# A change to a kernel

A Trainium2 kernel in raw Bass. Each change is traced through the code before it is run; then its result is given, and at the end why.

## The inputs

From the reference program:

~~~python
kernel_name = 'mk_decoder_preln_d1_seqx_r8_2ab441'
~~~

The reference program's inputs, by name, type and shape:

~~~text
x: float32 [4, 256, 128]
ctx_1024: float32 [4, 256, 128]
L0_attn_W_qkv: float32 [3072, 128]
L0_attn_b_qkv: float32 [3072]
L0_attn_W_o: float32 [128, 1024]
L0_attn_b_o: float32 [128]
L0_xattn_Wq: float32 [128, 128]
L0_xattn_bq: float32 [128]
L0_xattn_Wk: float32 [128, 128]
L0_xattn_bk: float32 [128]
L0_xattn_Wv: float32 [128, 128]
L0_xattn_bv: float32 [128]
L0_xattn_Wo: float32 [128, 128]
L0_xattn_bo: float32 [128]
L0_ffn_Wr: float32 [128, 8]
L0_ffn_br: float32 [8]
L0_ffn_W1: float32 [8, 128, 512]
L0_ffn_b1: float32 [8, 512]
L0_ffn_W2: float32 [8, 512, 128]
L0_ffn_b2: float32 [8, 128]
~~~

## The kernel

This version passes the check below. Parts that the changes do not touch are left out, as marked.

~~~python
from contextlib import ExitStack
import concourse.bass as bass
from concourse import mybir
F32 = mybir.dt.float32
F32R = mybir.dt.float32r
BF16 = mybir.dt.bfloat16
U32 = mybir.dt.uint32
ALU = mybir.AluOpType
ACT = mybir.ActivationFunctionType
AX = mybir.AxisListType.X
P = 128
B, S, D = 4, 256, 128
NT = B * S // P
TPB = S // P
H, E1 = 16, 64
HP = H // 2
DH = 8
NE, HID = 8, 512
NC = HID // P
EPS_LN, EPS_RMS = 1e-5, 1.1920929e-07
MASKED = -1.0e38
WARM_UP = 13
PARTS_Q = (0, 0, 0, 1, 1, 2)
PARTS_K = (0, 1, 2, 0, 1, 0)
MAX_ROW = DH * len(PARTS_Q)
LAST = D - 1
LOW = 32
LAST_HALF = NE // 2
DT, ST = TPB, NT - TPB
PAIRS = 2 * ST * P
CAP = 256
SPARE = PAIRS // (CAP + 1)
NS = NE + SPARE
ROW = D + 4
ORDER = tuple(range(NE // 2)) + tuple(j for i in range(SPARE) for j in ((NE + i, NE // 2 + i) if i < NE // 2 else (NE + i,)))
# ... lines 36 to 42 stand in the diff
    if value > 0:
        eng.wait_ge(sem, value)
def decoder_layer(nc, x, ctx_in, w_qkv, b_qkv, w_o, b_o, wq, bq, wk, bk, wv, bv, wo, bo,
                  wr, br, w1, b1, w2, b2, out):
    ctx = ExitStack()
    with ctx:
        def sb(name, shape, dt=F32):
            return ctx.enter_context(nc.sbuf_tensor(name, shape, dt))
        def sem(name):
            return ctx.enter_context(nc.semaphore(name))
        resid = sb("resid", [P, NT, D])
        def overlay(*layouts):
            made = []
            for n, layout in enumerate(layouts):
                kept = ctx if n == len(layouts) - 1 else ExitStack()
                made += [kept.enter_context(nc.sbuf_tensor(name, [P, cols], dt)) for name, cols, dt in layout]
# ... lines 59 to 66 stand in the diff
            [("wk_blk", 2048, F32), ("g_hi", 2048, F32R)], [("ctxT", 1024, F32), ("k_f", 1024, F32)],
            [("ovw", 4096, F32R)], [("q_mem1", 8192, BF16)])
        ovw = ovw[:, :].rearrange("p (r k n) -> p r k n", r=2, k=4)
        hid = [w[:, :].rearrange("p (c n) -> p c n", c=NC) for w in (hid_hi, hid_lo)]
        wk_blk = wk_mem[:, :].rearrange("p (hh n) -> p hh n", n=2 * D)
        q_mem = [q_mem0, q_mem1]
        q_st = [q_mem[b // 2][:, :].rearrange("p (r g n) -> p r g n", r=2, g=HP)[:, b % 2] for b in range(B)]
        px, w2_hi, g_lo, t_hi, t_lo = overlay(
            [("px", 4096, F32), ("w2_hi", 4096, F32R)],
            [("g_lo", 2048, F32R), ("t_hi", 3072, F32R), ("t_lo", 3072, F32R)])
        G = [w[:, :].rearrange("p (h n) -> p h n", n=D) for w in (g_hi, g_lo)]
        t_ring = [w[:, :].rearrange("p (h q) -> p h q", q=S) for w in (t_hi, t_lo)]
        yg = px[:, 0:PAIRS].rearrange("p (n d) -> p n d", d=D)
        px = px[:, :].rearrange("p (r n) -> p r n", r=2)
        wvT, v_sb, w1_hi = overlay([("wvT", 2048, F32R), ("v_sb", 2048, F32)], [("w1_hi", 4096, F32R)])
        wvT = wvT[:, :].rearrange("p (i n) -> p i n", i=2)
        v_sb = v_sb[:, :].rearrange("p (k n) -> p k n", k=2)
        p01, w1_lo, w2_lo, w1_raw, w2_raw = overlay(
            [("p01", H * S + H * P + HP * S, F32)], [("w1_lo", 4096, F32R), ("w2_lo", 4096, F32R)],
            [("w1_raw", 4096, F32), ("w2_raw", 4096, F32)])
        p0 = p01[:, 0:H * S].rearrange("p (h q) -> p h q", h=H)
        p1 = p01[:, H * S:H * S + H * P].rearrange("p (h q) -> p h q", h=H)
        zT = p01[:, H * S + H * P:].rearrange("p (c q) -> p c q", c=HP)
        wq_c = p01[:, 0:1024].rearrange("p (hh d) -> p hh d", d=D)
        wo_nat = p01[:, 6144:7168]
        ctx_nat = p01[:, 7168:8192].rearrange("p (t d) -> p t d", d=D)
        w1_p = [w[:, :].rearrange("p (e n) -> p e n", n=HID) for w in (w1_hi, w1_lo)]
        w2_p = [w[:, :].rearrange("p (n d) -> p n d", d=D) for w in (w2_hi, w2_lo)]
        w1_last = sb("w1_last", [P, LAST_HALF, HID])
        b_nat = sb("b_nat", [P, HP, 3])
        wgtT, yrow, woT = overlay([("wgtT", DT * P, F32R), ("yrow", 2 * CAP, F32)], [("woT", HP * D, F32)])
        yrow = yrow[:, :].rearrange("p (r n) -> p r n", r=2)
        woT = woT[:, :].rearrange("p (c d) -> p c d", d=D)
        n_parts, w1_late, nT, x_f = overlay([("n_parts", 2 * NT * P, F32R)], [("w1_late", LAST_HALF * HID, F32)], [("nT", NT * P, F32), ("x_f", 1024, F32)])
        last_halves = w1_last, w1_late[:, :].rearrange("p (e n) -> p e n", n=HID)
        n_parts = n_parts[:, :].rearrange("p (i n) -> p i n", i=2)
        x_f = x_f[:, :].rearrange("p (r n) -> p r n", r=2)
        negmax = sb("negmax", [P, 2, H])
        psums = sb("psums", [P, 2, H])
        rsum = sb("rsum", [P, 2, H])
        norm = sb("norm", [P, NT, D])
        stats = sb("stats", [P, NT, 6])
        mv = sb("mv", [P, 3, NT, 2])
        rstd = sb("rstd", [P, 3, NT])
        tmp8 = sb("tmp8", [P, 3, NT])
# ... lines 112 to 119 stand in the diff
        v_heads = v_pad[:, :, 0:(DH + 1) * H].rearrange("p t (h d) -> p t h d", d=DH + 1)
        n2T = sb("n2T", [P, S])
        q_f, q_r, q_part, x_lo = overlay([("q_f", S, F32), ("q_r", S, F32), ("q_part", 3 * S, BF16)],
                                         [("x_lo", 1024, F32R)])
        q_part = q_part[:, :].rearrange("p (i n) -> p i n", i=3)
        x_p = [w[:, :].rearrange("p (r n) -> p r n", r=2) for w in (x_hi, x_lo)]
        mneg = sb("mneg", [P, TPB, H])
        m_rest = sb("m_rest", [P, TPB, H])
        m_split = sb("m_split", [P, TPB, 2, 3, HP], BF16)
        m_part = sb("m_part", [3 * H, S], BF16)
        o_raw = sb("o_raw", [P, 4, S])
        k_r = o_raw[:, :, :].rearrange("p a n -> p (a n)")
        yT, y_dense = o_raw[:, 0:2, :], o_raw[:, 2, :]
        r_den = sb("r_den", [P, TPB, 16])
        o_n = sb("o_n", [P, TPB, D])
        oT = sb("oT", [P, S])
        wx = sb("wx", [P, 4, D])
        wqk = sb("wqk", [P, 2, D])
        bqk = sb("bqk", [P, 2])
        brow = sb("brow", [P, 3, D])
        wr_sb = sb("wr_sb", [P, NE])
        wr_last = sb("wr_last", [P, NE])
        b2_sb = sb("b2_sb", [P, D])
        pick_f = sb("pick_f", [P, NE])
        pick = sb("pick", [P, NE, P], F32R)
        ident = sb("ident", [P, P])
        ident_b = sb("ident_b", [P, P], BF16)
        mask = sb("mask", [P, 4, P], BF16)
        half = sb("half", [P, NT])
        score = sb("score", [P, NT, NE])
        top = sb("top", [P, NT, 8])
        top_i = sb("top_i", [P, NT, 8], U32)
        top_f = sb("top_f", [P, NT, 2])
        iota8 = sb("iota8", [P, NE])
        gate = sb("gate", [P, 4, NT])
# ... lines 155 to 157 left out
        xrow = sb("xrow", [P, ST, 2, ROW])
        pad = sb("pad", [P, ROW])
# ... lines 160 to 163 left out
        hots = [sb(f"hot{g}", [P, 2 * (t1 - t0) + 1, NE], BF16) for g, (t0, t1) in enumerate(ROUTED[:2])]
# ... lines 165 to 181 left out
        b2col = sb("b2col", [P, NS])
        xs = nc.dram_tensor("xs", [NS * CAP, ROW], F32, kind="Internal").ap()
        ys = nc.dram_tensor("ys", [PAIRS, D], F32, kind="Internal").ap()
        ps = ctx.enter_context(nc.psum_tensor("ps", [P, 8, 512], F32))
# ... lines 186 to 203 left out
        s_mv2, s_n2, s_xb2 = sem("s_mv2"), sem("s_n2"), sem("s_xb2")
        s_misc, s_misc_ev = sem("s_misc"), sem("s_misc_ev")
        s_qpart, s_qfree = sem("s_qpart"), sem("s_qfree")
        s_qst = [sem(f"s_qst{b}") for b in range(B)]
        s_mst = [sem(f"s_mst{b}") for b in range(B)]
        s_mx, s_mx_ev, s_msplit = sem("s_mx"), sem("s_mx_ev"), sem("s_msplit")
        s_st, s_px, s_pv, s_pv_ev = sem("s_st"), sem("s_px"), sem("s_pv"), sem("s_pv_ev")
        s_mv3, s_n3 = sem("s_mv3"), sem("s_n3")
        s_wdiff, s_wr = sem("s_wdiff"), sem("s_wr")
        s_wlast = [sem(f"s_wlast{i}") for i in range(2)]
        s_whi, s_wlo, s_w2hi, s_w2lo = sem("s_whi"), sem("s_wlo"), sem("s_w2hi"), sem("s_w2lo")
        s_pick, s_b2, s_zero = sem("s_pick"), sem("s_b2"), sem("s_zero")
        s_b1 = [sem(f"s_b1{i}") for i in range(2)]
        s_score, s_ed, s_wgt = sem("s_score"), sem("s_ed"), sem("s_wgt")
        s_gt, s_xf, s_xhi, s_xlo = sem("s_gt"), sem("s_xf"), sem("s_xhi"), sem("s_xlo")
        s_h, s_ha, s_hd, s_y = sem("s_h"), sem("s_ha"), sem("s_hd"), sem("s_y")
        s_yT = sem("s_yT")
        s_tab, s_init, s_copied, s_hot, s_pos, s_spare = (
            sem(n) for n in ("s_tab", "s_init", "s_copied", "s_hot", "s_pos", "s_spare"))
        s_xs, s_xr = sem("s_xs"), [sem(f"s_xr{i}") for i in range(3)]
        s_ovw = [sem(f"s_ovw{i}") for i in range(2)]
        s_b2T, s_yev, s_gate = sem("s_b2T"), sem("s_yev"), sem("s_gate")
        s_rank, s_rank_ev = sem("s_rank"), sem("s_rank_ev")
        s_ys = [sem(f"s_ys{i}") for i in range(2)]
        s_yg, s_sum = [sem(f"s_yg{i}") for i in range(B - 1)], sem("s_sum")
# ... lines 229 to 236 stand in the diff
            for (i, s0), ns in ((it, counts), (it2, counts2)):
                for s, n in enumerate(ns, s0):
# ... lines 239 to 244 stand in the diff
            1: [("T", 0, 4)],
            2: [("Z", -1, 2), ("T", 0, 5)],
            3: [("Z", -1, 3)],
            4: [("PJ", -1), ("T", 0, 6), ("T", 0, 7)],
            5: [("V", 0, 0)],
            6: [("n2T", -1), ("V", 0, 1), ("T", 1, 0)],
            7: [("T", 1, 1)],
            8: [("Z", 0, 0), ("T", 1, 2)],
            9: [("q", -1), ("Z", 0, 1)],
            10: [("T", 1, 3)],
        }
        slots = [[("T", 0, 0)], [("T", 0, 1)]]
        for b in range(B):
            at = {s: [(kind, b + db, *n) for kind, db, *n in units if 0 <= b + db < B] for s, units in BESIDE.items()}
            if b == 0:
                at = {s: [k for k in units if k not in (("T", 0, 4), ("T", 0, 5))] for s, units in at.items()}
                for s, u in zip((0, 1, 2, 2), range(2, 6)):
                    at.setdefault(s, []).append(("T", 0, u))
            for s in range(12):
                slot = [("S", b, s)]
                units = sorted(at.get(s, []), key=lambda k: IN_SLOT.index(k[0]))
                if b == 0 and s < 10:
                    units += [("P", 0, s)]
                maxima_now, turn = max_plan.get((b, s), ([], []))
                units = maxima_now[:1] + units + maxima_now[1:] + turn
                slots.append(slot + units)
        last = B - 1
        for b in range(B):
# ... lines 273 to 288 stand in the diff
                if b == 0:
                    slot += tail.get(g, [])
                if g in (2, 4, 6):
                    slot += [("CO", b, g // 2 - 1)]
                if g == 0 and 1 <= b < last:
                    slot += [("CO", b - 1, 3)]
                slot += maxima_now[1:2] + turn + (tail.get(g, []) if b else []) + maxima_now[2:] + more.get((b, g), [])
                slots.append(slot)
        x_units, i = [], 0
        while i < len(SEQ):
            n = 2 if SEQ[i + 1:i + 2] and SEQ[i + 1][0] == SEQ[i][0] else 1
            x_units.append(tuple(range(i, i + n)))
            i += n
        x_of = {i: (x, h) for x, tiles in enumerate(x_units) for h, i in enumerate(tiles)}
        x_kind = [SEQ[tiles[0]][0] for tiles in x_units]
        slots.append([("CO", last, 3), ("oq0", last), ("oT0", last), ("W2", 0, 5), ("oq1", last), ("oT1", last),
                      ("wo", last), ("W2", 0, 6), ("OV", 0), ("WU", 0)])
        beside = {(0, 1, "h"): [("W2", 0, 7)], (2, 0, "h"): [("NT", 2)], (2, 1, "h"): [("RT", 2)],
                  (3, 0, "h"): [("EX", 0)], (3, 1, "h"): [("GS", 0), ("EX", 1)], (4, 0, "h"): [("EX", 2)],
                  (4, 1, "h"): [("GT", 0)], (5, 1, "h"): [("WT", 0), ("GS", 1)]}
        y_done = {}
        for i in range(len(SEQ) + 1):
            slot = [("X", x) for x, tiles in enumerate(x_units) if x == i == 0 or x and tiles[0] == i + 1]
            for u in range(2):
                if i:
                    slot += [("Y", i - 1, u)]
# ... lines 315 to 321 left out
                    slot += [("H", i, u)]
                slot += beside.get((i, u, "h"), [])
            if i == NS + 2:
                slot += [("B2", 0)]
            slots.append(slot)
        slots.append([("YD", 0), ("YO", 0)])
        MISC = ("PJ", "n2T", "q", "mT", "oq0", "oT0", "oq1", "oT1", "wo", "NT", "RT", "WT", "BT", "YT", "YO")
        misc_at = {k: i for i, k in enumerate(k for slot in slots for k in slot if k[0] in MISC)}
        X_BANK, R_BANK = 6, 5
        ring = [k for slot in slots for k in slot if k[0] in "TVZ"]
        ring_bank = {k: 3 + i % 3 for i, k in enumerate(ring)}
        G_BANK, Y_BANK = (0, 1, 2, 7), {"D": 4, "S": 3}
        def score_bank(k):
            return k % 3
        def out_bank(m):
            return 3 + m % 2
        def hidden_bank(n):
            return (5, 1, 2, 0)[n % NC]
        def last_in(bank, users):
            return max((n for n, used in users if used == bank), default=-1)
        score_banks = [score_bank(k) for k in range(2 * HP * B)]
        hidden_banks = [hidden_bank(n) for n in range(2 * len(SEQ))]
        flat = [k for slot in slots for k in slot]
        max_bank, max_before, in_bank = {}, {}, {}
        z_all = flat.index(("Z", B - 1, 3))
        for at, key in enumerate(flat):
# ... lines 348 to 355 stand in the diff
        block = ctx.enter_context(nc.Block())
        def split(eng, step, dst, src, rest, done, before):
            eng.tensor_copy(dst[0], src).then_inc(done, 1)
            eng.wait_ge(done, before + 1)
            step(eng.tensor_tensor(rest, src, dst[0], ALU.subtract))
            eng.tensor_copy(dst[1], rest).then_inc(done, 1)
            eng.wait_ge(done, before + 2)
            eng.tensor_tensor(dst[2], rest, dst[1], ALU.subtract).then_inc(done, 1)
        def split_q(eng, step, b):
            eng.wait_ge(s_misc_ev, misc_at[("q", b)] + 1)
            if b >= 1:
                eng.wait_ge(s_qst[b - 1], 16 * 12)
            split(eng, step, [q_part[:, i, :] for i in range(3)], q_f[:, :], q_r[:, :], s_qpart, 3 * b)
        def load_qkv(eng, i):
            eng.dma_start(w_in[:, 768 * i:768 * (i + 1)].rearrange("p (hh n) -> p hh n", hh=2),
                          w_qkv.rearrange("(hh p c) d -> p hh (c d)", p=P, c=3)[:, 2 * i:2 * i + 2, :]
                          ).then_inc(s_w[i], 16)
        @block.sync
        def _(sp):
            for i in range(2):
                sp.dma_start(resid[:, 4 * i:4 * i + 4, :], x.rearrange(tiles, p=P)[:, 4 * i:4 * i + 4, :]
                             ).then_inc(s_x[i], 16)
            for i in (0, 2):
                load_qkv(sp, i)
            sp.dma_start(wo_nat, w_o).then_inc(s_wo, 16)
            sp.dma_start(ctx_nat, ctx_in.rearrange(tiles, p=P)).then_inc(s_ctx, 16)
            for i, w in enumerate((wq, wk, wv, wo)):
                sp.dma_start(wx[:, i, :], w).then_inc(s_wx, 16)
            with nc.allow_non_contiguous_dma(reason="128 biases, in the order of the permuted columns"):
                for i, v in enumerate((bq, bk)):
                    for par in range(2):
                        sp.dma_start(bqk[64 * par:64 * par + 64, i:i + 1],
                                      v[64 * par:64 * par + 64].rearrange("(g d) -> d g", d=DH)).then_inc(s_ffnb, 16)
            for i, v in enumerate((b_o, bv, bo)):
# ... lines 390 to 395 left out
            for par in range(2):
                for n, part in enumerate(PARTS_K):
                    r = 64 * par + DH * n
                    sp.dma_start(k_st[r:r + DH, :, :], k_part[64 * par:64 * par + 64, part, :]).then_inc(s_kst, 16)
            def stack_q(b):
                sp.wait_ge(s_qpart, 3 * (b + 1))
                sp.wait_ge(s_qfree, b // 2 + 1)
                for par in range(2):
                    for n, part in enumerate(PARTS_Q):
                        r = 64 * par + DH * n
                        sp.dma_start(q_st[b][r:r + DH, :, S * par:S * par + S],
                                     q_part[64 * par:64 * par + 64, part, :]
                                     ).then_inc(s_qst[b], 16)
            def stack_m(b):
                sp.wait_ge(s_misc_ev, misc_at[("mT", b)] + 1)
                for par in range(2):
                    r = 64 * par + MAX_ROW
                    sp.dma_start(q_st[b][r:r + 3, :, S * par:S * par + S], m_part[24 * par:24 * par + 24, :]
# ... lines 414 to 419 left out
            sp.dma_start(xs.rearrange("(n p) d -> p n d", p=P), pad[:, :].unsqueeze(1).to_broadcast([P, 2 * NS, ROW])
# ... lines 421 to 430 left out
            sp.wait_ge(s_misc, misc_at[("PJ", B - 1)] + 1)
# ... lines 432 to 457 left out
            for i, (n0, n1) in enumerate(XR_PARTS):
                sp.dma_start(xr[:, 2 * n0:2 * n1, :], xs.rearrange("(n p) d -> p n d", p=P)[:, 2 * n0:2 * n1, :]
                             ).then_inc(s_xr[i], 16)
            def spare_weights(o):
# ... lines 462 to 464 left out
                for k, w in enumerate((w1_hi, w1_lo, w2_hi, w2_lo)):
# ... lines 466 to 469 left out
            sp.wait_ge(s_st, 2 * HP * B)
# ... lines 471 to 473 left out
            for n in range(2):
                sp.wait_ge(s_ys[n], 32 * len(range(n, NS, 2)))
            for b in range(B - 1):
# ... lines 477 to 479 left out
            for b in range(B - 1):
# ... lines 481 to 484 left out
            sp.dma_start(out.rearrange(tiles, p=P)[:, ST:NT, :], resid[:, ST:NT, :]).then_inc(s_out, 16)
            sp.wait_ge(s_out, 16 * B)
        @block.gpsimd
        def _(pool):
# ... lines 489 to 532 left out
            pool.wait_ge(s_n1, NT)
            pool.wait_ge(s_wx, 112)
            pool.tensor_tensor(resid[:, :, :], resid[:, :, :],
                               brow[:, 0:1, :].to_broadcast([P, NT, D]), ALU.add).then_inc(s_xb, 1)
            pool.wait_ge(s_set_ev, KEYS_OUT)
            split(pool, step, [k_part[:, i, :] for i in range(3)], k_f[:, :], k_r, s_kpart, 0)
            pool.memset(q_mem0[:, :].bitcast(F32), 0.0).then_inc(s_qfree, 1)
# ... lines 540 to 550 left out
            def norm_3(b):
                if b == B - 1:
                    pool.wait_ge(s_misc, misc_at[("n2T", b)] + 1)
                    step(pool.memset(norm[:, ST:NT, LAST:D], 1.0))
# ... lines 555 to 588 left out
            def collect(j):
                pool.wait_ge(s_misc_ev, misc_at[("YT", j)] + 1)
                for h in range(2):
                    pool.indirect_dma_start(ys, bass.IndirectOffsetOnAxis(xr[:, 2 * ORDER[j] + h, D:D + 1].bitcast(U32), 0),
# ... lines 593 to 626 left out
            pool.wait_ge(s_t_lo, HP * B)
# ... lines 628 to 630 left out
            pool.wait_ge(s_misc, misc_at[("PJ", B - 1)] + 1)
# ... lines 632 to 666 left out
            for j in range(NS):
                collect(j)
            for b in range(B - 1):
                add_pairs(b)
        @block.tensor
        def _(pe):
# ... lines 673 to 699 left out
            def ring_free(key):
                k = ring.index(key)
                if k >= 3:
                    kind, b, i = ring[k - 3]
                    if kind == "T":
                        pe.wait_ge(s_t_lo, HP * b + i + 1)
# ... lines 706 to 709 left out
                return ps[:, ring_bank[key], :]
            def n_of(c0, n):
                return [n_parts[:, i, c0:c0 + n] for i in range(2)]
            def t_of(b, u):
                if b == 0:
                    pe.wait_ge(s_set_lo, 2 + u // 2)
                bank = ring_free(("T", b, u))
                for h in (2 * u, 2 * u + 1):
                    last = products(bank[:, S * (h % 2):S * (h % 2) + S], [g[:, h, :] for g in G], n_of(S * b, S))
                last.then_inc(s_t, 1)
            def prepare(n):
                bank = 6 + n % 2
# ... lines 722 to 731 left out
                cols = ps[:, bank, :].rearrange("p (c n) -> p c n", n=P)
# ... lines 733 to 739 left out
                for c in range(4):
# ... lines 741 to 747 left out
                    elif n < 8:
                        if c == 0:
                            last = pe.matmul(ps[:, bank, :], wqk[:, 1, :], ctxT[:, 512 * (n % 2):512 * (n % 2) + 512],
# ... lines 751 to 754 left out
            def scores(b, s):
                k = 12 * b + s
                ge(pe, s_exp, k - 2)
                bank = ps[:, k % 3, :]
                if s % 3 < 2:
                    u = HP * b + 2 * (s // 3) + s % 3
                    pe.wait_ge(s_t_lo, u + 1)
                    for a, t in ((0, 0), (1, 0), (0, 1)):
                        pe.matmul(bank, n_parts[:, a, S * b:S * b + P], t_ring[t][:, 2 * (u % 6):2 * (u % 6) + 2, :],
                                  start=(a + t == 0), stop=False)
                    pe.matmul(bank.rearrange("p (h q) -> p h q", h=2)[:, :, 0:P], ident_b[:, :], mask[:, 0:2, :],
                              start=False, stop=True).then_inc(s_sc, 1)
                else:
                    u = HP * b + 2 * (s // 3)
                    for a, t in ((0, 0), (1, 0), (0, 1)):
                        pe.matmul(bank, n_parts[:, a, S * b + P:S * b + S], t_ring[t][:, 2 * (u % 6):2 * (u % 6) + 4, P:S],
                                  start=(a + t == 0), stop=False)
                    pe.matmul(bank, ident_b[:, :], mask[:, :, :], start=False, stop=True).then_inc(s_sc, 1)
            def values(b, i):
# ... lines 774 to 776 left out
                bank = ring_free(("V", b, i))
                kt, hf = i % 2, i // 2
                products(bank, n_of(S * b + P * kt, P), [wvT[:, j, 512 * hf:512 * hf + 512] for j in range(2)]
                         ).then_inc(s_v, 1)
            def heads_out(b, zu):
                bank = ring_free(("Z", b, zu))
                pe.wait_ge(s_exp, 12 * b + 3 * zu + 3)
                pe.wait_ge(s_v_ev, 4 * b + 2 * (zu // 2) + 2)
                for pair in (2 * zu, 2 * zu + 1):
                    c0 = S * (pair % 2)
                    for kt in range(2):
                        for hp in range(2):
                            h = 2 * pair + hp
                            v = v_sb[:, kt, E1 * h:E1 * h + E1]
                            o = bank[64 * hp:64 * hp + 64, c0:c0 + S]
# ... lines 792 to 796 left out
            def project(b):
# ... lines 798 to 800 left out
                pe.wait_ge(s_z_ev, 4 * b + 4)
                for i in range(TPB):
                    for c in range(HP):
                        last = pe.matmul(ps[:, 7, P * i:P * i + P], zT[:, c, P * i:P * i + P], woT[:, c, :],
                                         start=(c == 0), stop=(c == HP - 1))
                last.then_inc(s_misc, 1)
            def misc(key):
                if misc_at[key] == 0:
                    pe.wait_ge(s_vx_ev, 2)
                ge(pe, s_misc_ev, misc_at[key])
            def query(b, n):
                if n == 0:
                    misc(("n2T", b))
                    pe.wait_ge(s_n2, TPB * (b + 1))
                    for i in range(TPB):
                        last = pe.transpose(ps[:, 7, P * i:P * i + P], norm[:, TPB * b + i, :], ident[:, :])
                else:
                    misc(("q", b))
                    last = pe.matmul(ps[:, 7, 0:S], wqk[:, 0, :], n2T[:, :], start=True, stop=True)
                last.then_inc(s_misc, 1)
            def max_scores(b, u):
                g, qt = u // 2, u % 2
                if u == 0:
                    pe.wait_ge(s_qst[b], 16 * 12)
                    if b == 0:
                        pe.wait_ge(s_kst, 16 * 12)
# ... lines 827 to 835 stand in the diff
            def max_turn(b):
                misc(("mT", b))
                pe.wait_ge(s_msplit, b + 1)
                for i in range(TPB):
                    last = pe.matmul(ps[0:3 * H, 7, P * i:P * i + P], m_split[:, i, :, :, :].rearrange("p r n g -> p (r n g)"),
                                     ident_b[:, :], start=True, stop=True)
                last.then_inc(s_misc, 1)
            def cross_scores(b, g, kt):
                if g == 0 and kt == 0:
                    pe.wait_ge(s_mst[b], 16 * 2)
                k = 2 * (HP * b + g) + kt
                if k < 3:
                    pe.wait_ge(s_exp, 12 * B - 2 + k)
                else:
                    pe.wait_ge(s_px, last_in(score_banks[k], enumerate(score_banks[:k])) + 1)
                pe.matmul(ps[:, score_banks[k], :], k_st[:, g, S * b + P * kt:S * b + P * kt + P], q_st[b][:, g, :],
                          start=True, stop=True).then_inc(s_st, 1)
            def cross_out(b, g4):
                pe.wait_ge(s_px, 16 * b + 4 * g4 + 4)
                m = 2 * b + g4 // 2
                if m < 2:
                    pe.wait_ge(s_z_ev, 4 * B)
                else:
                    pe.wait_ge(s_pv_ev, last_in(out_bank(m), ((n, out_bank(n)) for n in range(m))) + 1)
                for kt in range(2):
                    for j in range(4):
# ... lines 862 to 866 left out
            def out_step(b, n):
# ... lines 868 to 877 left out
                else:
                    misc(("wo", b))
# ... lines 880 to 883 left out
            def expert_step(kind, n):
                misc((kind, n))
                if kind == "NT":
                    pe.wait_ge(s_n3, ROUTED[n][1])
                    for i, t in enumerate(range(*ROUTED[n])):
                        rows = norm[:, t, :] if t >= ST else xrow[:, t, 0, 0:D]
                        last = pe.transpose(ps[:, 7, P * i:P * i + P], rows, ident[:, :])
                elif kind == "RT":
                    pe.wait_ge(s_pick, 3)
                    for i, t in enumerate(range(*ROUTED[n])):
                        last = pe.matmul(ps[:, 7, NE * i:NE * i + NE], nT[:, P * t:P * t + P], wr_sb[:, :],
                                         start=True, stop=True)
                elif kind == "BT":
                    pe.wait_ge(s_b2, 32)
                    last = pe.transpose(ps[:, 7, 0:P], b2_sb[:, :], ident[:, :])
                elif kind == "WT":
                    pe.wait_ge(s_wgt, 1)
                    for t in range(DT):
                        last = pe.transpose(ps[0:LOW + NE, 7, P * t:P * t + P], wgt_p[:, t, :].bitcast(F32), ident[:, :])
                elif kind == "YT":
                    pe.wait_ge(s_yev, n + 1)
                    for h in range(2):
                        last = pe.transpose(ps[:, 7, P * h:P * h + P], yT[:, n % 2, P * h:P * h + P], ident[:, :])
                else:
                    pe.wait_ge(s_yT, 1)
                    for t in range(DT):
                        last = pe.transpose(ps[:, 7, P * t:P * t + P], y_dense[:, P * t:P * t + P], ident[:, :])
                last.then_inc(s_misc, 1)
            def ranks(g):
# ... lines 913 to 919 stand in the diff
                pe.wait_ge(s_hot, 2 * g + 1)
                count = ps[:, R_BANK, 0:NE * (n + 1)].rearrange("p (j e) -> p j e", e=NE)
                pe.matmul(count, below[:, :], one[:, :, :], start=True, stop=False)
                if g == 1:
                    pe.wait_ge(s_hot, 2)
                    pe.matmul(count, ones[:, :], seen[:, :].unsqueeze(1).to_broadcast([P, n + 1, NE]), start=False, stop=False)
                for j in range(n):
                    last = pe.matmul(count[:, j + 1:n + 1, :], ones[:, :], one[:, j:j + 1, :].to_broadcast([P, n - j, NE]),
                                     start=False, stop=(j == n - 1))
                last.then_inc(s_rank, 1)
            def rows_in(x):
                if x == 0:
                    pe.wait_ge(s_mx_ev, 16 * B)
                elif x_kind[x - 1] == "D":
                    pe.wait_ge(s_xf, x_kind[:x].count("D"))
                else:
                    pe.wait_ge(s_xlo, x)
                if x == x_kind.index("D"):
                    pe.wait_ge(s_misc_ev, misc_at[("WT", 0)] + 1)
                for n, i in enumerate(x_units[x]):
                    kind, j = SEQ[i]
                    if kind == "D":
                        last = pe.matmul(ps[:, X_BANK, CAP * n:CAP * n + CAP], pick[:, j, :], wgtT[:, :], start=True, stop=True)
                    else:
                        j = ORDER[j]
                        pe.wait_ge(s_xr[next(q for q, (n0, n1) in enumerate(XR_PARTS) if j < n1)], 16)
                        for h in range(2):
                            c0 = CAP * n + P * h
                            last = pe.transpose(ps[:, X_BANK, c0:c0 + P], xr[:, 2 * j + h, 0:D], ident[:, :])
                last.then_inc(s_gt, 1)
            def warm():
                pe.wait_ge(s_px, last_in(1, enumerate(score_banks)) + 1)
                for i in range(WARM):
                    pe.matmul(ps[:, 1, :], ident_b[:, :], mask[:, :, :], start=True, stop=True)
            def hidden(i, u):
# ... lines 955 to 958 left out
                bank = hidden_banks[n]
# ... lines 960 to 965 left out
                before = last_in(bank, enumerate(hidden_banks[:n]))
                if before >= 0:
                    pe.wait_ge(s_hd, before + 1)
                elif bank < 3:
                    pe.wait_ge(s_px, last_in(bank, enumerate(score_banks)) + 1)
                else:
                    pe.wait_ge(s_rank_ev, 2)
                for n in range(2):
# ... lines 974 to 978 left out
                    last = products(ps[:, bank, CAP * n:CAP * n + CAP], w,
                                    [part[:, x % 2, CAP * half_x:CAP * half_x + CAP] for part in x_p])
                last.then_inc(s_h, 1)
            def combine(i, u):
                kind, at = SEQ[i]
                j = ORDER[at] if kind == "S" else at
                bank = ps[:, Y_BANK[kind], 0:CAP]
                if u == 0 and (kind == "D" or j < NE):
                    pe.wait_ge(s_w2lo, j + 1)
                if at == 0 and u == 0:
                    pe.wait_ge(s_pv_ev, last_in(Y_BANK[kind], ((m, out_bank(m)) for m in range(2 * B))) + 1)
# ... lines 990 to 994 left out
                for n in range(2):
# ... lines 996 to 1001 left out
                    pe.matmul(bank, w[0], h[0], start=(opens and n == 0), stop=False)
                    pe.matmul(bank, w[1], h[0], start=False, stop=False)
                    last = pe.matmul(bank, w[0], h[1], start=False, stop=(closes and n == 1))
# ... lines 1005 to 1007 left out
            for at, slot in enumerate(slots):
                if at == 2:
                    n_turn(1)
                for kind, b, *i in slot:
# ... lines 1012 to 1025 left out
                    elif kind == "MX":
                        max_scores(b, *i)
                    elif kind == "mT":
# ... lines 1029 to 1031 left out
                    elif kind == "CO":
                        cross_out(b, *i)
                    elif kind in ("oq0", "oT0", "oq1", "oT1", "wo"):
                        out_step(b, ("oq0", "oT0", "oq1", "oT1", "wo").index(kind))
# ... lines 1036 to 1045 left out
                    elif kind == "PS":
                        ranks(b)
                    elif kind in ("NT", "RT", "BT", "WT", "YT", "YO"):
                        expert_step(kind, b)
        @block.scalar
        def _(act):
# ... lines 1052 to 1086 left out
            def t_high(b, u):
                k = HP * b + u
                act.wait_ge(s_t, k + 1)
                if k >= 6:
                    last_use = k - 6
                    act.wait_ge(s_sc, 12 * (last_use // HP) + 3 * (last_use % HP // 2) + 3)
                bank = ps[:, ring_bank[("T", b, u)], :]
                act.copy(t_ring[0][:, 2 * (k % 6):2 * (k % 6) + 2, :], bank.rearrange("p (h q) -> p h q", h=2)
                         ).then_inc(s_t_hi, 1)
            def probabilities(b, u):
                k = 12 * b + u
                act.wait_ge(s_max, k + 1)
                bank = ps[:, k % 3, :]
# ... lines 1100 to 1104 left out
                for i, h in enumerate(heads):
                    dst = p0[:, h, :] if kt == 0 else p1[:, h, :]
                    last = act.activation(dst, bank[:, n * i:n * i + n], ACT.Exp, bias=negmax[:, kt, h:h + 1],
# ... lines 1108 to 1117 left out
            def max_out(b):
                act.wait_ge(s_misc, misc_at[("mT", b)] + 1)
# ... lines 1120 to 1127 left out
            def cross_probabilities(b, g, kt):
                k = 2 * (HP * b + g) + kt
# ... lines 1130 to 1132 left out
                act.activation(px[:, (g // 2) % 2, c0:c0 + 512], ps[:, score_banks[k], :], ACT.Exp,
                               scale=SCALE_X).then_inc(s_px, 1)
            def cross_copy(b, i):
# ... lines 1136 to 1138 left out
                if i == 0:
                    ge(act, s_misc, misc_at[("oq1", b - 1)] + 1 if b else 0)
# ... lines 1141 to 1182 left out
            def expert_copy(kind, n):
# ... lines 1184 to 1187 left out
                elif kind == "NT":
# ... lines 1189 to 1205 left out
            for at, slot in enumerate(slots):
# ... lines 1207 to 1211 left out
                for kind, b, *i in slot:
# ... lines 1213 to 1220 left out
                    elif kind == "mT":
# ... lines 1222 to 1224 left out
                    elif kind == "CO" and i[0] % 2 == 1:
                        cross_copy(b, i[0] // 2)
                    elif kind in ("oT0", "oT1"):
                        out_copy(b, int(kind == "oT1"))
                    elif kind == "WS":
                        weight_high(*i)
                    elif kind == "W2":
# ... lines 1232 to 1236 left out
                    elif kind == "XC":
# ... lines 1238 to 1240 left out
                    elif kind in ("NT", "EX", "BT", "WT", "YD"):
                        expert_copy(kind, b)
        @block.vector
        def _(dve):
# ... lines 1245 to 1285 left out
            def t_low(b, u):
                k = HP * b + u
                dve.wait_ge(s_t_hi, k + 1)
                bank = ps[:, ring_bank[("T", b, u)], :]
                heads = slice(2 * (k % 6), 2 * (k % 6) + 2)
                dve.tensor_tensor(t_ring[1][:, heads, :], bank.rearrange("p (h q) -> p h q", h=2),
# ... lines 1292 to 1341 left out
            def cross_max(b, u):
                g, qt = u // 2, u % 2
                dve.wait_ge(s_mx, 16 * b + u + 1)
                dve.tensor_reduce(mneg[:, qt, :].rearrange("p (r g) -> p r g", r=2)[:, :, g],
                                  ps[:, max_bank[("MX", b, u)], :].rearrange("p (h k) -> p h k", h=2), AX, ALU.max,
                                  negate=True).then_inc(s_mx_ev, 1)
            def split_max(b):
                whole = mneg[:, :, :].rearrange("p t (r g) -> p t r g", r=2)
                rest = m_rest[:, :, :].rearrange("p t (r g) -> p t r g", r=2)
                part = [m_split[:, :, :, i, :] for i in range(3)]
                if b >= 1:
                    dve.wait_ge(s_misc, misc_at[("mT", b - 1)] + 1)
                dve.wait_ge(s_mx_ev, 16 * (b + 1))
                step(dve.tensor_copy(part[0], whole))
                step(dve.tensor_tensor(rest, whole, part[0], ALU.subtract))
                step(dve.tensor_copy(part[1], rest))
                dve.tensor_tensor(part[2], rest, part[1], ALU.subtract).then_inc(s_msplit, 1)
# ... lines 1359 to 1362 left out
            def cross_normalise(b, qt):
# ... lines 1364 to 1366 left out
                for par in range(2):
                    src = turned[:, :, :, :].rearrange("p g (a r) c -> p g a r c", r=2)[:, :, :, par, 0:DH]
                    den = r_den[:, qt, :].rearrange("p (g a r) -> p g a r", g=4, r=2)[:, :, :, par]
                    last = (dve.tensor_tensor(o_n[:, qt, 64 * par:64 * par + 64].rearrange("p (g a d) -> p g a d", g=4, d=DH),
                                           src, den.unsqueeze(3).to_broadcast([P, 4, 2, DH]), ALU.mult))
                last.then_inc(s_misc_ev, 1)
            def cross_residual(b):
                dve.wait_ge(s_misc, misc_at[("wo", b)] + 1)
                dve.wait_ge(s_xb2, b + 1)
                residual(2, b, s_misc_ev, misc_at[("wo", b)] + 1, s_mv3)
            def best_two(n):
                t0, t1 = ROUTED[n]
                ts = slice(t0, t1)
                dve.wait_ge(s_misc, misc_at[("RT", n)] + 1)
                dve.tensor_copy(score[:, ts, :], ps[:, 7, 0:(t1 - t0) * NE].rearrange("p (t e) -> p t e", e=NE)
                                ).then_inc(s_misc_ev, 1)
                dve.wait_ge(s_misc_ev, misc_at[("RT", n)] + 1)
# ... lines 1384 to 1407 left out
            def gates():
                ts = slice(ST, NT)
# ... lines 1410 to 1462 left out
            def spares():
# ... lines 1464 to 1477 left out
                dve.tensor_reduce(b2col[:, NE:NS], spare[:, 1, :, :], AX, ALU.add).then_inc(s_spare, 1)
            def gated(x):
# ... lines 1480 to 1483 left out
                dve.tensor_tensor(x_f[:, n % 2, :].rearrange("p (e q) -> p e q", e=2),
                                  ps[:, X_BANK, :].rearrange("p (e q) -> p e q", e=2),
                                  nT[:, ST * P:NT * P].unsqueeze(1).to_broadcast([P, 2, CAP]), ALU.mult).then_inc(s_xf, 1)
# ... lines 1487 to 1501 left out
            def finish_rows():
                dve.wait_ge(s_misc, misc_at[("YO", 0)] + 1)
                dve.wait_ge(s_n3, NT)
                dve.tensor_tensor(resid[:, ST:NT, :], ps[:, 7, 0:CAP].rearrange("p (t d) -> p t d", d=D),
                                  resid[:, ST:NT, :], ALU.add).then_inc(s_misc_ev, 1)
            pending = []
            for slot in slots[2:]:
# ... lines 1509 to 1511 left out
                    pending, fresh = fresh, pending
                else:
                    fresh, pending = pending + fresh, []
                for kind, b, u in fresh:
                    if kind == "T":
                        t_low(b, u)
                    else:
                        prepare_low(u - 2)
                for kind, b, *i in slot:
                    if kind == "V":
                        values_out(b, *i)
                    elif kind == "P" and i[0] >= 8:
                        cross_values(i[0] - 8)
                    elif kind == "PJ":
                        self_residual(b)
                    elif kind == "MX":
                        cross_max(b, *i)
                        if i[0] == 2 * HP - 1:
                            split_max(b)
                    elif kind in ("oq0", "oq1"):
                        cross_normalise(b, int(kind == "oq1"))
                    elif kind == "wo":
                        cross_residual(b)
                    elif kind == "RT":
                        best_two(b)
                    elif kind == "GT":
# ... lines 1538 to 1544 stand in the diff
                    elif kind == "OV":
                        spares()
                    elif kind == "H":
                        relu_low(b, *i)
                    elif kind == "X":
                        if x_kind[b] == "D":
                            gated(b)
                        rows_low(b)
                    elif kind == "YT":
                        rows_out(b)
                    elif kind == "YO":
                        finish_rows()
_INS = ['x', 'ctx_1024', 'L0_attn_W_qkv', 'L0_attn_b_qkv', 'L0_attn_W_o', 'L0_attn_b_o',
        'L0_xattn_Wq', 'L0_xattn_bq', 'L0_xattn_Wk', 'L0_xattn_bk', 'L0_xattn_Wv', 'L0_xattn_bv',
        'L0_xattn_Wo', 'L0_xattn_bo', 'L0_ffn_Wr', 'L0_ffn_br', 'L0_ffn_W1', 'L0_ffn_b1', 'L0_ffn_W2', 'L0_ffn_b2']
def kernel(**inputs):
    import numpy as _np
    import concourse.bacc as _bacc
    from concourse import mybir as _mybir
    from concourse.bass_utils import run_bass_kernel_spmd as _run
    nc = _bacc.Bacc("TRN2", target_bir_lowering=False, num_devices=1)
    arrays, args = {}, []
    for name in _INS:
        a = _np.ascontiguousarray(inputs[name])
        arrays[f"in_{name}"] = a
        args.append(nc.dram_tensor(f"in_{name}", a.shape, _mybir.dt.from_np(a.dtype), kind="ExternalInput").ap())
    shape = arrays["in_x"].shape
    args.append(nc.dram_tensor("out_dram", shape, _mybir.dt.float32, kind="ExternalOutput").ap())
# ... lines 1573 to 1575 left out
~~~

## The check

Each version is built for the chip and then run in the instruction-level simulator with its race detector on. The run must end, and the outputs must be finite and agree with the reference within bounds. A version can fail by a data race, a semaphore race, a deadlock, NaN or inf, wrong values, a read of memory that it has not written, or a refusal by the build. The simulator fills memory that was never written with NaN and refuses most reads of bytes that still belong to an earlier tile. The race detector takes semaphore waits and drains, with what follows from them, as order. Queue order serves between TensorE's matmuls and transposes, except in the row-tile case below; on another engine it does not order a compute instruction's write after an earlier compute instruction's read, whatever the distance. It also counts as data races, when nothing orders them, two engines on one PSUM bank and 32-partition quadrant, reads included; two matmuls from different row tiles of one tiling mode into one bank and quadrant; and two Pool instructions in which different Q7 cores both read or both write the same 16 partitions, the cores being counted from each operand's start partition. A wait on an engine's compute instruction covers its earlier compute instructions. Most reads of SBUF or PSUM bytes last written under another tensor's name are refused, padding included.

## Change 1, to the kernel above

~~~diff
--- before.py
+++ after.py
@@ -36,7 +36,7 @@
 SEQ = tuple([("S", j) for j in range(NS)] + [("D", e) for e in range(NE)])
 ROUTED = ((0, 2 * TPB), (2 * TPB, ST), (ST, NT))
 FIRST_OUT = 3
-WARM = 24
+WARM = 8
 TWO_ONES = 1.0 + 0x3F80 / 2.0 ** 23
 SCALE_X = float(DH) ** -0.5
 def ge(eng, sem, value):
@@ -59,8 +59,9 @@
                 if kept is not ctx:
                     kept.close()
             return made
-        w_in, q_mem0, hid_hi, hid_lo = overlay([("w_in", 4096, F32)], [("q_mem0", 8192, BF16)],
-                                               [("hid_hi", 2048, F32R), ("hid_lo", 2048, F32R)])
+        xr, w_in, q_mem0 = overlay([("xr", 2 * NS * ROW, F32)], [("w_in", 4096, F32)], [("q_mem0", 8192, BF16)])
+        xr = xr[:, :].rearrange("p (n d) -> p n d", d=ROW)
+        k_st, hid_hi, hid_lo = overlay([("k_st", HP * NT * P, BF16)], [("hid_hi", 2048, F32R), ("hid_lo", 2048, F32R)])
         w_nat = w_in[:, 0:3072].rearrange("p (hh c d) -> p hh c d", c=3, d=D)
         wv_c = w_in[:, 3072:4096].rearrange("p (hh d) -> p hh d", d=D)
         wk_mem, g_hi, ctxT, k_f, ovw, q_mem1 = overlay(
@@ -112,8 +113,6 @@
         negm = sb("negm", [P, 3, NT])
         x_hi, k_part = overlay([("x_hi", 1024, F32R)], [("k_part", 3 * NT * P, BF16)])
         k_part = k_part[:, :].rearrange("p (i n) -> p i n", i=3)
-        xr, k_st = overlay([("xr", 2 * NS * ROW, F32)], [("k_st", HP * NT * P, BF16)])
-        xr = xr[:, :].rearrange("p (n d) -> p n d", d=ROW)
         k_mem = k_st
         k_st = k_st[:, :].rearrange("p (g n) -> p g n", g=HP)
         v_pad = sb("v_pad", [P, NT, (DH + 1) * H + 32])
@@ -229,8 +228,8 @@
         tiles = "b (i p) d -> p (b i) d"
         MAXIMA = (((2, 5), (1, 1, 1, 2, 2, 1, 1), (3, 0), (1, 1, 2, 2, 1), (3, 5)),
                   ((3, 5), (1, 2, 1, 2, 2, 1, 1), (B, 0), (2, 2, 2), (B, 4)),
-                  ((B, 3), (1, 2, 2, 2, 2), (B + 1, 0), (1, 2, 2, 2), (B + 1, 4)),
-                  ((B + 1, 5), (2, 3, 3), (B + 2, 0), (3, 3, 1, 1), (B + 2, 5)))
+                  ((B, 3), (1, 2, 2, 2, 2), (B + 1, 0), (1, 2, 2, 2), (B + 1, 4)))
+        MX_BESIDE = 6
         max_plan = {}
         for b, (it, counts, it2, counts2, turn) in enumerate(MAXIMA):
             units = [("MX", b, u) for u in range(2 * HP)]
@@ -239,6 +238,8 @@
                     max_plan.setdefault((i, s), ([], []))[0].extend(units[:n])
                     units = units[n:]
             max_plan.setdefault(turn, ([], []))[1].append(("mT", b))
+        for u in range(MX_BESIDE):
+            max_plan.setdefault((B + 2, u), ([], []))[0].append(("MX", B - 1, u))
         IN_SLOT = ("V", "T", "n2T", "q", "Z", "PJ")
         BESIDE = {
             0: [("V", -1, 2), ("V", -1, 3)],
@@ -273,16 +274,18 @@
             units = [("oq0", b - 1), ("oT0", b - 1), ("oq1", b - 1), ("oT1", b - 1), ("wo", b - 1)] if b else \
                 [("V", last, 2), ("V", last, 3), ("Z", last, 2), ("Z", last, 3), ("PJ", last), ("n2T", last), ("q", last)]
             tail = {}
-            for g, unit in zip(((0, 0, 1, 2, 3, 5.5, 6.5), (1.5, 2.5, 3, 4.5, 5.5), (0.5, 1.5, 2, 3, 3.5), (-1, 0, 0.5, 1.5, 2))[b], units):
+            for g, unit in zip(((0, 0, 1, 2, 3, 5.5, 6.5), (1.5, 2.5, 3, 4.5, 5.5), (0.5, 1.5, 2, 3, 3.5), ())[b], units):
                 tail.setdefault(g, []).append(unit)
             more = {(1, 4): [("WS", 0, 0)], (1, 5): [("WS", 0, 1)], (1, 6): [("WS", 0, 2)],
                     (1, 7): [("WS", 0, 3), ("BT", 0)], (2, 0): [("WS", 0, 4)], (2, 1): [("WS", 0, 5)],
-                    (2, 2): [("WS", 0, 6)], (2, 3): [("WS", 0, 7)], (2, 4): [("XC", 0)], (2, 5): [("W2", 0, 0)],
-                    (2, 7): [("W2", 0, 1), ("NT", 0)], (3, 0): [("XC", 1), ("PS", 0)], (3, 1): [("W2", 0, 2)],
-                    (3, 2): [("PX", 0)], (3, 3): [("W2", 0, 3)], (3, 4): [("NT", 1)], (3, 5): [("RT", 1), ("XC", 2)],
-                    (3, 6): [("W2", 0, 4)], (3, 6.5): [("PS", 1)]}
+                    (2, 4): [("WS", 0, 6), ("XC", 0)], (2, 6): [("NT", 0), ("WS", 0, 7)], (2, 7): [("RT", 0), ("W2", 0, 0)],
+                    (3, 0): [("PS", 1)], (3, 0.5): [("PL", 1)], (3, 3): [("W2", 0, 4)]}
             if b == last:
-                slots.append([("CO", b - 1, 3), ("RT", 0), ("oq0", b - 1)])
+                rest = [("MX", b, u) for u in range(MX_BESIDE, 2 * HP)]
+                slots.append(rest[0:1] + [("CO", b - 1, 3)] + rest[1:3] + [("PS", 0), ("XC", 1), ("oq0", b - 1)] + rest[3:4] +
+                             [("oT0", b - 1), ("W2", 0, 1), ("oq1", b - 1)] + rest[4:5] + [("oT1", b - 1), ("PL", 0),
+                              ("W2", 0, 2), ("wo", b - 1)] + rest[5:] + [("W2", 0, 3), ("mT", b), ("PX", 0), ("NT", 1), ("XC", 2),
+                              ("RT", 1)])
             for g in range(HP):
                 maxima_now, turn = max_plan.get((B + b, g), ([], []))
                 slot = [("CS", b, g, 0)] + tail.get(g - 0.5, []) + more.get((b, g - 0.5), []) + maxima_now[:1] + [("CS", b, g, 1)]
@@ -348,8 +351,11 @@
             if key[0] == "MX":
                 n = len(max_bank)
                 bank = 6 if at < z_all or n % 2 == 0 else 5
+                if key[1] == B - 1 and key[2] >= MX_BESIDE:
+                    bank = (0, 1, 2, 6)[(key[2] - MX_BESIDE) % 4]
                 max_bank[key], max_before[key], in_bank[bank] = bank, in_bank.get(bank, 0), n + 1
         first_in_5 = next(k for k in max_bank if max_bank[k] == 5)
+        all_in_5 = in_bank[5]
         XR_PARTS = ((0, 2), (2, 6), (6, NS))
         N1T_OUT = 6
         KEYS_OUT = N1T_OUT + 8
@@ -827,9 +833,12 @@
                         pe.wait_ge(s_vx_ev, 1)
                 if ("MX", b, u) == first_in_5:
                     pe.wait_ge(s_z_ev, 4 * B)
+                bank = max_bank["MX", b, u]
+                if bank < 3 and max_before["MX", b, u] == 0:
+                    pe.wait_ge(s_px, last_in(bank, enumerate(score_banks[:2 * HP * (B - 1)])) + 1)
                 ge(pe, s_mx_ev, max_before[("MX", b, u)])
                 for par in range(2):
-                    last = pe.matmul(ps[:, max_bank[("MX", b, u)], S * par:S * par + S],
+                    last = pe.matmul(ps[:, bank, S * par:S * par + S],
                                      q_st[b][:, g, S * par + P * qt:S * par + P * qt + P],
                                      k_st[:, g, S * b:S * b + S], start=True, stop=True)
                 last.then_inc(s_mx, 1)
@@ -913,7 +922,7 @@
                 one = hots[g]
                 n = one.shape[1] - 1
                 if g == 0:
-                    pe.wait_ge(s_mx_ev, 16 * B)
+                    pe.wait_ge(s_mx_ev, all_in_5)
                 else:
                     pe.wait_ge(s_rank_ev, g)
                 pe.wait_ge(s_tab, 9)
@@ -1538,7 +1547,7 @@
                         gates()
                     elif kind == "GS":
                         two_gates(b)
-                    elif kind == "PS":
+                    elif kind == "PL":
                         places(b)
                     elif kind == "PX":
                         carry()
~~~

### Trace

**Step 1. The hunks.**
- `WARM` 24 to 8: fewer bank 1 filler matmuls.
- `xr` joins the overlay of `w_in` and `q_mem0`; `k_st` joins that of `hid_hi`, `hid_lo`. The old `xr`/`k_st` overlay goes.
- `MAXIMA` loses its batch 3 row; `MX_BESIDE = 6` puts MX(3,0..5) in slots (6,0..5).
- Batch 3 `tail` is empty; `more` moves WS, W2, XC, NT, RT, PS, PL; the slot before batch 3 is rewritten.
- MX(3,6..15) get banks 0, 1, 2, 6; `all_in_5` is new.
- `max_scores`: an `s_px` wait for banks below 3.
- `ranks(0)`: waits for `all_in_5` instead of 64.
- DVE's `places` hangs on "PL" instead of "PS".

**Step 2. Overlay sizes.** Only the last layout is kept, so it must be the longest. ST = 6, PAIRS = 1536, SPARE = 1536 // 257 = 5, NS = 13. `xr` takes 2·13·132·4 = 13728 B, and `q_mem0` 16384 B. `k_st` is 8·8·128·2 = 16384 B, and the two `hid` tensors together are 16384 B. Nothing sticks out, and the total is unchanged: 32768 B before and after. `k_mem = k_st` still runs before the rearrange.

**Step 3. Is `q_mem0` still read when `xr` lands?** `q_mem[b // 2]` makes it batches 0 and 1 only. The `xr` load brings back rows scattered by `places`; places(1) needs ranks(1), which PE issues in slot (3,0), after every MX and CS of batch 1. The exact sync waits are left out, but the data chain already passes PE's last read. `w_in` died before the `q_mem0` memset, as before. `xr` is written under its own name before the transposes.

**Step 4. Is `k_st` still read when `hid` is written?** The first `hid` write follows `s_h` from a hidden matmul. That matmul stands behind CS(3,7,1) on PE, and a wait on it covers PE's earlier instructions. No bytes of `k_st` are needed later. This closes. `k_st` has no predecessor in its new place, so an early `k_mem` fill hits nothing older.

**Step 5. Count of MX.** Batch 2: 1+2+2+2+2 = 9 and 1+2+2+2 = 7, in all 16. Batch 3: 6 in slots, then `rest` of 10: `[0:1]`, `[1:3]`, `[3:4]`, `[4:5]`, `[5:]` give 1+2+1+1+5 = 10. Order 0..15 holds, so `s_mx_ev` counts stay aligned.

**Step 6. Banks of MX(3,6..15).** They run 0,1,2,6,0,1,2,6,0,1. MX(3,6): `last_in(0, score_banks[:48])` = 45, so `s_px` ≥ 46. MX(3,7): 46, so ≥ 47. MX(3,8): 47, so ≥ 48. All three CS are already issued on PE, and ACT can drain them. MX(3,9) in bank 6 waits for `s_mx_ev` ≥ 53, the reduce of MX(3,4). MX(3,10) waits for 55, the reduce of MX(3,6). DVE reaches these in the same slot order.

**Step 7. Does CS(3,0,0) overwrite bank 0 under the reduce of MX(3,14)?** Its own wait is only `s_px` ≥ 46. But it first waits for `s_mst[3]` ≥ 32. That DMA follows `s_misc_ev` of mT(3), after PE's mT, which waits for `s_msplit` ≥ 4; `split_max(3)` waits for `s_mx_ev` ≥ 64. All ten reduces are ordered before it. CS k = 49, 50 follow on PE. Banks 0 to 2 are safe.

**Step 8. Bank 5.** The MX number is 48 + u, and odd numbers go to bank 5 for u < 6, so the last is u = 5: `in_bank[5]` = 54. ranks(0) waits for 54 and stands after MX(3,8). No later MX takes bank 5. ranks(1) waits for `s_rank_ev` ≥ 1 and `s_hot` ≥ 3. Bank 6 goes to X only after `s_mx_ev` ≥ 64.

**Step 9. PS and PL.** PE: PS0, then RT1, PS1. DVE: PL0, PX0, best_two(1), PL1. That is the old relative order. `more` key (3, 0.5) is read at g = 1 by `g - 0.5`. PS(1) needs best_two(1), whose RT(1) is issued before it. There is no cycle here.

**Step 10. Bank 7 chain.** `misc_at` is rebuilt from the slots. New order: NT0, RT0, oq0(2), oT0, oq1, oT1, wo(2), mT(3), NT1, RT1. Each engine evacuates in slot order. NT(1) needs `s_n3` ≥ 6, hence wo(2), which precedes it. CO(2,3) precedes oq0(2). cross_copy(3,0) waits for oq1(2), now earlier.

**Step 11. nT over w1_late.** NT(0) now precedes WS(0,7). Does the nT write hit bytes still needed for expert 7? Tiles 0..3 write columns 0:512, the row of expert 4 in `w1_late`; expert 7 has 1536:2048. WS 4, 5 and 6 are still earlier on ACT. NT(1) writes 512:768, expert 5. The bytes needed for expert 7 are untouched.

**Step 12. Pool order.** DVE's printed chain has no WS branch, so low weight parts probably run on Pool. If Pool held a wait for WS 7's high part before norm_3(1), PE's NT(0), ACT's NT copy and then WS 7 would form a cycle. The deciding lines (632 to 666) are left out. For norm_3(2) the picture is better: W2 0..3 and PL0 all come before NT(1).

**Step 13. Sync order.** W2 0..3 now precede mT(3) on ACT. If the w2 loads stood behind `stack_m(3)`, that would be a cycle. The lines are left out. The printed wait on PJ(B-1) stands in the sync stream, and that event also frees the p01 bytes, so an early load is possible.

**Step 14. Warm and W2.** W2 stays in order 0..7: one at (2,7), three in the slot before batch 3, one at (3,3), then 5, 6 and 7. WS stays 0..7. `warm` keeps its `s_px` wait for bank 1.

**Step 15. Weighing.** No printed line shows a fault. The riskiest new access is the use of banks 0 to 2 by MX(3,6..15), closed at entry by the `s_px` wait and at exit by `pe.wait_ge(s_mst[b], 16 * 2)`. What remains is a possible hang through unseen Pool or sync order. The forecast is a pass.

Verdict before the run: it passes the check (chance of passing: 70 in 100).

### Result

The version passed the check. It also gave the right result on a Trainium2 chip.

## Why change 1 passed

A near version failed with a data race:

~~~text
RaceCondition: Single-core race (core 0)
WRITE(xr) without proper synchronization with prior op READ(k_st) which is PE instruction #1046, but this WRITE is only synchronized with PE instructions through #1045. The current op is SDMA packets on HWDGE queue of SP (qSPDynamicHW) engines 0,1,2,3,4,5,6,7,8,9,10,11,12,13,14,15 (#105 on engine 0).
Prior Instruction I-2293 :  PE Matmult wait:S[s_px]>=48 out=[dt.float32@ps_set+1024:[[4096, 128], [1, 512]]] in=[dt.bfloat16@q_mem1_set+4608:[[8192, 128], [1, 512]], dt.bfloat16@k_st_set+1792:[[8192, 128], [1, 128]]] start_tensor_calc=True stop_tensor_calc=True tile_size=(128, 128) tile_position=(0, 0)  update:S[s_st]++1
[cut]
~~~

From that version to this one:

~~~diff
--- before.py
+++ after.py
@@ -60,6 +60,7 @@
                     kept.close()
             return made
-        w_in, q_mem0, hid_hi, hid_lo = overlay([("w_in", 4096, F32)], [("q_mem0", 8192, BF16)],
-                                               [("hid_hi", 2048, F32R), ("hid_lo", 2048, F32R)])
+        xr, w_in, q_mem0 = overlay([("xr", 2 * NS * ROW, F32)], [("w_in", 4096, F32)], [("q_mem0", 8192, BF16)])
+        xr = xr[:, :].rearrange("p (n d) -> p n d", d=ROW)
+        k_st, hid_hi, hid_lo = overlay([("k_st", HP * NT * P, BF16)], [("hid_hi", 2048, F32R), ("hid_lo", 2048, F32R)])
         w_nat = w_in[:, 0:3072].rearrange("p (hh c d) -> p hh c d", c=3, d=D)
         wv_c = w_in[:, 3072:4096].rearrange("p (hh d) -> p hh d", d=D)
@@ -113,6 +114,4 @@
         x_hi, k_part = overlay([("x_hi", 1024, F32R)], [("k_part", 3 * NT * P, BF16)])
         k_part = k_part[:, :].rearrange("p (i n) -> p i n", i=3)
-        xr, k_st = overlay([("xr", 2 * NS * ROW, F32)], [("k_st", HP * NT * P, BF16)])
-        xr = xr[:, :].rearrange("p (n d) -> p n d", d=ROW)
         k_mem = k_st
         k_st = k_st[:, :].rearrange("p (g n) -> p g n", g=HP)
~~~

The place most easily broken is the reuse of `k_st`'s bytes. The change pulls `("PS", 1)` and `("PL", 1)` to the start of batch 3, so the rows can come back into `xr` while `cross_scores` still reads `k_st`.

The near version keeps `xr, k_st = overlay(...)`. Its message names the SP queue's write of `xr` against a matmul on `k_st_set+1792` and `q_mem1_set+4608`. 1792 = 1024·1 + 256·3 + 0 and 4608 = 4096 + 512·1, so this is `("CS", 3, 1, 0)`. The DMA was ordered only through the PE instruction just before it (likely the last matmul of `ranks(1)`).

Here `xr, w_in, q_mem0 = overlay(...)` puts the rows over `q_mem0`, which serves batches 0 and 1 only. PE read it before the point that the DMA is ordered after. `k_st, hid_hi, hid_lo = overlay(...)` puts `k_st` under buffers that are first filled after `s_h`, from a matmul issued after every `("CS", ...)`. By the check's stated rule, a wait on an engine's compute instruction covers its earlier compute instructions.

The trace in hindsight. Steps 3 and 4 decided it: they close both new owners of the bytes, and the near run confirms that this was the live risk. Step 15 is false in "The riskiest new access is the use of banks 0 to 2": the overlay of `xr` is the one shown to fail when left as it was. The counts in steps 2 and 5 to 10 hold on recount, among them 46, 47, 48, 53, 55 and `all_in_5` = 54. Step 3 leans on left-out sync waits. Step 11's tie of WS numbers to rows of `w1_late` is a guess, since `weight_high` is not printed. Steps 12 and 13 left possible cycles in the Pool and sync order open; the pass settles that none hangs.

To carry over. When a schedule change moves a DMA load earlier, list the last reader of every buffer that shares its bytes, and check that the load is ordered after that reader's instruction on its engine. Moving the overlay to a buffer that dies earlier must be checked for both the load and the displaced tenant.
